# A change to a kernel

A Trainium2 kernel in raw Bass. Each change is traced through the code before it is run; then its result is given, and at the end why.

## The inputs

From the reference program:

~~~python
kernel_name = 'mk_gps_d1_gnn_r8_bff6d9'
~~~

The reference program's inputs, by name, type and shape:

~~~text
x: float32 [384, 1024]
src: int32 [12288]
dst: int32 [12288]
edge_type_5: int32 [12288]
L0_gnn_edge_type_weights: float32 [4]
L0_gnn_wq: float32 [1024, 1024]
L0_gnn_bq: float32 [1024]
L0_gnn_wk: float32 [1024, 1024]
L0_gnn_bk: float32 [1024]
L0_gnn_wv: float32 [1024, 1024]
L0_gnn_bv: float32 [1024]
L0_gnn_wiq: float32 [1024, 1024]
L0_gnn_biq: float32 [1024]
L0_gnn_wik: float32 [1024, 1024]
L0_gnn_bik: float32 [1024]
L0_gnn_wiv: float32 [1024, 1024]
L0_gnn_biv: float32 [1024]
L0_gnn_wo: float32 [1024, 1024]
L0_gnn_bo: float32 [1024]
L0_mix_Wq: float32 [1024, 1024]
L0_mix_bq: float32 [1024]
L0_mix_Wk: float32 [1024, 1024]
L0_mix_bk: float32 [1024]
L0_mix_Wv: float32 [1024, 1024]
L0_mix_bv: float32 [1024]
L0_mix_Wo: float32 [1024, 1024]
L0_mix_bo: float32 [1024]
L0_ffn_base_W: float32 [1024, 1024]
L0_ffn_base_b: float32 [1024]
L0_ffn_disc_mu: float32 [8, 1024]
L0_ffn_disc_sigma: float32 [8, 1024]
L0_ffn_down_W: float32 [8, 1024, 64]
L0_ffn_down_b: float32 [8, 64]
L0_ffn_up_W: float32 [8, 64, 1024]
L0_ffn_up_b: float32 [8, 1024]
L0_ffn_conv_W: float32 [8, 1024, 1024]
L0_ffn_conv_b: float32 [8, 1024]
~~~

## The kernel

This version passes the check below. Parts that the changes do not touch are left out, as marked.

~~~python
from contextlib import ExitStack
import concourse.bass as bass
from concourse import mybir
F32 = mybir.dt.float32
F32R = mybir.dt.float32r
I32 = mybir.dt.int32
U32 = mybir.dt.uint32
ALU = mybir.AluOpType
ACT = mybir.ActivationFunctionType
X = mybir.AxisListType.X
ds = bass.ds
P = 128
N = 384
D = 1024
NT = N // P
KB = D // P
HD = 64
HALF = 512
E = 12288
CH = E // P
CJ = 3
STEPS = CH // CJ
STREAMS = 4
SP_ROWS = P // 2
DEEP = CH // STREAMS
QUARTERS = (1, 2, 3, 0)
DEAD = 262144.0
EXPERTS = 8
R = 64
EPS = 1e-5
SCALE = 1.0 / HD ** 0.5
ABSENT = -1e30
FAINTEST = 1e-30
SLOTS = 3
WARM = 21
FILL = 4
FIRST = 32
QUAD = 32
NQ = P // QUAD
JOBS = 40
SPARE = 4
A_SLOTS = (0, 1, 2, SLOTS + SPARE - 1)
A_USES = [(A_SLOTS[a % 4], a // 4) for a in range(FIRST)]
A_BANKS = (0, 1, 6, 7)
DEPTH = len(A_SLOTS) - 1
def adds(j):
    return j - j // GROUP
def slot_use(r):
    return r % SLOTS, FIRST // 4 + r // SLOTS
V2_JOBS = ((0, 1, 2, 3), (5, 6, 7, 8))
K2_FIRST = 4
GROUP = 4
SHARE = HD // GROUP
def pair_jobs(j):
    first = 9 + 4 * j
    if j == KB - 1:
        return None, first + 1, first, first + 2
    return first, first + 1, first + 2, first + 3
TAIL = [slot_use(JOBS + b) for b in range(23)]
SPARE_FIRST = (0, 0, 0, FIRST // 4)
C_USES = TAIL[:16]
E_USES = [(SLOTS + n, SPARE_FIRST[n]) for n in range(SPARE)] + TAIL[16:20]
V_USES = [(SLOTS + n, SPARE_FIRST[n] + 1) for n in range(SPARE)] + TAIL[20:23] + [(SLOTS, 2)]
BIAS_ROW = 96
def score_bank(h, t):
    return 1 if h and t == NT - 1 else 2 + 3 * h + t
V2_BANKS = ((2, 3, 4), (5, 6, 7))
C_ORDER = (((1, 0), (1, 1), (0, 0), (0, 1), (0, 2), (1, 2), (1, 3), (0, 3)),
           ((1, 0), (1, 1), (1, 2), (1, 3), (0, 0), (0, 1), (0, 2), (0, 3)))
C_BANKS = ((3, 4, 6), (0, 5, 2))
E_BANKS = ((3, 2, 6), (0, 4, 5))
V_BANKS = (1, 7)
LN_BANKS = ((6, 4, 2), (6, 4, 0))
C_ID, C_TRI, C_ONES, C_EIDX, C_ONE, C_ALL = 0, 128, 256, 384, 392, 520
def gps_layer(nc, x, out, weights, conv, down, upT, up_b, down_b, conv_b, disc, bias_cols,
              rows, edge_weights, edge_rows, edge_cols, consts):
    with ExitStack() as ctx:
        def sb(name, shape, dt):
            return ctx.enter_context(nc.sbuf_tensor(name, shape, dt))
        def sem(name):
            return ctx.enter_context(nc.semaphore(name))
        key_dram = nc.dram_tensor("key_dram", [CH, P], F32, kind="Internal").ap()
        turn_dram = [nc.dram_tensor(f"turn{h}", [P, NT * N], F32, kind="Internal").ap() for h in range(2)]
        tables = [nc.dram_tensor(f"table{g}", [N * N, 1], F32, kind="Internal").ap() for g in range(STREAMS)]
# ... lines 85 to 91 left out
        Q2 = sb("Q2", [P, KB, N], F32)
        V2 = sb("V2", [P, KB, N], F32)
        mask = sb("mask", [P, NT, N], F32)
        U = sb("U", [P, 6 * D], F32)
        x_rows = U[:, 0:NT * D].rearrange("p (t d) -> p t d", t=NT)
# ... lines 97 to 128 left out
        def raw_value(j):
            return v2_rows[:, :, j * P:(j + 1) * P] if j else mix_v.rearrange(rows_of_three, t=NT)
        ecol = v2f[:, 1536:1536 + 3 * CH]
        ekey = v2f[:, 1824:1824 + CH]
# ... lines 133 to 140 left out
        nmax = sb("nmax", [P, 2, NT], F32)
        ssum = sb("ssum", [P, 2, NT], F32)
        rsum = sb("rsum", [P, 2, NT], F32)
        tiny = sb("tiny", [P, 32], F32)
        PS = ctx.enter_context(nc.psum_tensor("PS", [P, 8, HALF], F32))
        raw += [V2[:].rearrange("p k n -> p (k n)")[:, n * D:(n + 1) * D] for n in range(3)]
        raw += [mask[:].rearrange("p t n -> p (t n)")[:, 0:D]]
        for part, k_tile, p_tile in ((w_hi, T1[0], probT[0]), (w_lo, T1[1], probT[1])):
            part += [k_tile[:].rearrange("p k n -> p (k n)")[:, n * D:(n + 1) * D] for n in range(3)]
            part += [p_tile[:].rearrange("p t n -> p (t n)")[:, 0:D]]
        row_bo = Q2[:].rearrange("p k n -> p (k n)")[:, 0:2 * D].rearrange("p (r d) -> p r d", r=2)
        k2f = U[:, NT * D:2 * NT * D]
        blank = Q2[:, 0:NT, :]
        nothing = Q2[:, NT:2 * NT, :]
        bias_rows = k2f[BIAS_ROW:BIAS_ROW + 2, 0:D]
        raw_down = k2f[:, D:D + KB * R].rearrange("p (k r) -> p k r", k=KB)
        raw_up = k2f[:, D + 512:D + 512 + KB * R].rearrange("p (k r) -> p k r", k=KB)
        raw_upb = k2f[:, 2 * D:2 * D + KB]
        raw_downb = k2f[:, 2 * D + 8:2 * D + 9]
        h_low = k2f[:, 2 * D + 16:2 * D + 16 + N]
        h_sum = k2f[:, 2 * D + 400:2 * D + 400 + N]
        xn_T = V2[:]
        sq_junk = k2f[:, 2 * D + 16:2 * D + 16 + N]
        sq_junk_act = k2f[:, 2 * D + 400:2 * D + 400 + N]
        t0h = T0[0][:].rearrange("p k n -> p (k n)")
        t0l = T0[1][:].rearrange("p k n -> p (k n)")
        wd = t0h[:, 0:KB * P].rearrange("p (k m) -> p k m", k=KB)
        hT = [t0h[:, D:D + N], t0h[:, D + N:D + 2 * N]]
        aug = [t0l[:, c * D:(c + 1) * D].rearrange("p (k m) -> p k m", k=KB) for c in range(2)]
        pc = [T2[c][:].rearrange("p k n -> p (k n)")[:, 0:D] for c in range(2)]
        disc_in = sb("disc_in", [P, 2, EXPERTS, KB], F32)
        dterm = sb("dterm", [P, 5, EXPERTS, KB], F32)
        moments = sb("moments", [P, 4, KB], F32)
        loss = sb("loss", [P, 5, EXPERTS], F32)
        pick_i = sb("pick_i", [P, 1], I32)
        w_in = [sem(f"w_in{s}") for s in range(SLOTS + SPARE)]
        hi_ready = [sem(f"hi_ready{s}") for s in range(SLOTS + SPARE)]
        lo_ready = [sem(f"lo_ready{s}") for s in range(SLOTS + SPARE)]
        w_used = [sem(f"w_used{s}") for s in range(SLOTS + SPARE)]
        cst_in = sem("cst_in")
        const_in = sem("const_in")
        ew_in = sem("ew_in")
        edges_in = sem("edges_in")
# ... lines 184 to 260 left out
        loss_sum = sem("loss_sum")
        idx_ready = sem("idx_ready")
        small_in = sem("small_in")
        convb_in = sem("convb_in")
        down_hi = sem("down_hi")
        down_ready = sem("down_ready")
        aug_hi = sem("aug_hi")
        aug_ready = sem("aug_ready")
        aug_zero = sem("aug_zero")
        hdown_done = sem("hdown_done")
        hlow_ready = sem("hlow_ready")
        h_step = sem("h_step")
        hT_hi = sem("hT_hi")
        hT_ready = sem("hT_ready")
        pc_hi = sem("pc_hi")
        base_in = sem("base_in")
        pc_zero = sem("pc_zero")
        bias_hi = sem("bias_hi")
        bias_ready = sem("bias_ready")
        pc_ready = sem("pc_ready")
        y_done = sem("y_done")
        y_ready = sem("y_ready")
        stored = sem("stored")
        block = ctx.enter_context(nc.Block())
        @block.sync
        def _(sp):
            def load_weights(slot, use, src):
                sp.wait_ge(lo_ready[slot], use + 1)
                sp.dma_start(raw[slot][:], src).then_inc(w_in[slot], 16)
            for t in range(NT):
                sp.dma_start(x_rows[:, t, 0:HALF], x[t * P:(t + 1) * P, 0:HALF]).then_inc(x_in[t][0], 16)
            sp.wait_ge(x_in[1][0], 16)
            load_weights(*A_USES[0], weights[0])
            sp.wait_ge(x_in[2][0], 16)
            load_weights(*A_USES[1], weights[1])
            sp.dma_start(cst[:, C_TRI:C_ALL], consts[:, C_TRI:C_ALL]).then_inc(cst_in, 16)
            sp.dma_start(erow_i, edge_rows).then_inc(edges_in, 16)
            sp.dma_start(ecol_i, edge_cols).then_inc(edges_in, 16)
            sp.dma_start(bias[:], bias_cols).then_inc(const_in, 16)
            sp.dma_start(disc_in[:], disc).then_inc(const_in, 16)
            load_weights(*A_USES[2], weights[2])
            for a in range(3, FIRST + 2):
                if a < FIRST:
# ... lines 304 to 315 left out
            def blocks_out(j, h):
                sp.wait_ge(block_ready, j * 6 + 3 * h + 3)
                if j:
                    sp.wait_ge(turned_in[h], 64 * j)
                sp.dma_start(turn_dram[h], blocks).then_inc(block_out, 16)
            def turned_back(j, h):
                sp.wait_ge(block_out, 16 * (2 * j + h + 1))
                if h and j:
                    sp.wait_ge(pT_ready, 2 * j)
                for c in range(NQ):
                    sp.dma_start(landing[h][c * QUAD:(c + 1) * QUAD, :].rearrange("j (a y) -> j a y", a=NQ),
                                 turn_dram[h].rearrange("(a j) (c y) -> c j a y", a=NQ, c=NQ)[c]
                                 ).then_inc(turned_in[h], 16)
# ... lines 329 to 339 left out
                load_weights(*slot_use(n + 3), weights[35 + n])
            for b in range(5, 16):
                load_weights(*C_USES[b], weights[72 + b])
                if b == 7:
                    sp.wait_ge(ml_ready, KB)
                    sp.wait_ge(score_read, KB * 6 + 1)
                if 7 <= b < 11:
                    load_weights(*E_USES[(b - 7)], weights[72 + 16 + (b - 7)])
            for e in range(4, 8):
                load_weights(*E_USES[e], weights[72 + 16 + e])
            sp.wait_ge(x2_turned, NT)
            sp.dma_start(bias_rows[0:1, :], rows[2:3, :]).then_inc(base_in, 16)
            sp.wait_ge(idx_ready, 1)
            expert = sp.value_load(pick_i[0:1, 0:1], min_val=0, max_val=EXPERTS - 1)
            sp.dma_start(raw_down, down[ds(expert, 1)].rearrange("a p k r -> (a p) k r")).then_inc(small_in, 16)
            sp.dma_start(raw_up, upT[ds(expert, 1)].rearrange("a p k r -> (a p) k r")).then_inc(small_in, 16)
            sp.dma_start(raw_upb, up_b[ds(expert, 1)].rearrange("a p k -> (a p) k")).then_inc(small_in, 16)
            sp.dma_start(raw_downb[0:R, :], down_b[ds(expert, 1)].rearrange("a r o -> (a r) o")).then_inc(small_in, 16)
            sp.dma_start(bias_rows[1:2, :], conv_b[ds(expert, 1)]).then_inc(convb_in, 16)
            for b, (s, use) in enumerate(V_USES):
                load_weights(s, use, conv[ds(expert * 8 + b, 1)].rearrange("a p n -> (a p) n"))
            for half in range(2):
                c = slice(half * HALF, (half + 1) * HALF)
                for t in range(NT):
                    sp.wait_ge(y_ready, half * NT + t + 1)
                    mine = P if half * NT + t < 2 * NT - 1 else SP_ROWS
                    sp.dma_start(out[t * P:t * P + mine, c], x_rows[0:mine, t, c]).then_inc(stored, 16)
            sp.wait_ge(stored, 16 * (2 * NT + 1))
        @block.gpsimd
        def _(pool):
            def split_lo(slot, use):
                pool.wait_ge(hi_ready[slot], use + 1)
                pool.tensor_tensor(w_lo[slot][:], raw[slot][:], w_hi[slot][:].bitcast(F32),
                                   ALU.subtract).then_inc(lo_ready[slot], 1)
            pool.dma_start(ew[:], edge_weights.partition_broadcast(P)).then_inc(ew_in, 16)
            given = [(lo_ready[s], 1) for s in range(SLOTS + SPARE)] + [
                (w_used[s], 1) for s in range(SLOTS + SPARE)] + [
                (where_ready, 2), (score_read, 1),
                (mixv_ready, 1), (mix_ready, 1), (o_summed, 1)] + [(b, 1) for b in bank_free]
            for n, (s, k) in enumerate(given):
                pool.memset(tiny[:, n:n + 1], 0.0).then_inc(s, k)
            pool.memset(blank, ABSENT).then_inc(blanked, 1)
            pool.memset(nothing, 0.0).then_inc(blanked, 1)
            pool.wait_ge(blanked, 2)
            pool.wait_ge(w_in[A_USES[0][0]], 16)
            for g in QUARTERS:
                pool.dma_start(tables[g].rearrange("(t p n) o -> p t (n o)", t=NT, p=P),
                               nothing if g else blank).then_inc(scattered[g], 16)
            pool.wait_ge(key_calc, 1)
            pool.dma_start(key_dram, erow[:, 0:P]).then_inc(key_out, 16)
            pool.wait_ge(prep, 7)
            pool.wait_ge(scattered[0], 16)
            pool.dma_start(tables[0][::N + 1, :].rearrange("(t p) o -> p (t o)", p=P),
                           ew[:, 3:4].broadcast_to([P, NT]), allow_slow_non_contiguous=True).then_inc(scattered[0], 16)
            for k in range(CH):
                g = QUARTERS[k % STREAMS]
                pool.wait_ge(where_ready, k // CJ + 3)
                pool.wait_ge(scattered[g], 16 * (k // STREAMS + 1 + (g == 0)))
                pool.indirect_dma_start(
                    tables[g], bass.IndirectOffsetOnAxis(ap=where[:, k:k + 1], axis=0),
                    evalue[:, k:k + 1], None, bounds_check=N * N - 1,
                    oob_is_err=False).then_inc(scattered[g], 16)
            for g, into in [(1, later[0]), (2, later[1]), (3, later[2]), (0, mask[:])]:
                pool.wait_ge(scattered[g], 16 * (DEEP + 1 + (g == 0)))
# ... lines 404 to 407 left out
            def mix_lo(j):
                pool.wait_ge(mh_ready, j + 1)
                high, low = (T2[c][:, j, :].rearrange(rows_of_three, t=NT) for c in range(2))
                pool.tensor_tensor(low, raw_value(j), high.bitcast(F32),
                                   ALU.subtract).then_inc(ml_ready, 1)
            def out_lo(j):
                pool.wait_ge(oh_ready, j + 1)
                high, low = (T0[c][:, j, :].rearrange("p (t a i) -> p a t i", t=NT, a=NQ) for c in range(2))
                pool.tensor_tensor(low, attn_o.rearrange("p (a t i) -> p a t i", t=NT, a=NQ), high.bitcast(F32),
                                   ALU.subtract).then_inc(ol_ready, 1)
            def values(j):
                mine = v2_rows[:, :, j * P:(j + 1) * P].rearrange("p t (h d) -> p t h d", h=2)
                pool.wait_ge(v_copied, 2 * NT)
                if j:
                    pool.wait_ge(pv_done, 2 * j)
                pool.tensor_copy(vs[:, :, :, 0:HD], mine).then_inc(vh_ready, 1)
                pool.wait_ge(vh_ready, j + 1)
                pool.tensor_tensor(vs[:, :, :, HD:P], mine, vs[:, :, :, 0:HD].bitcast(F32),
                                   ALU.subtract).then_inc(vs_ready, 1)
# ... lines 427 to 441 left out
            pool.wait_ge(feat_ready, KB // GROUP)
            pool.dma_start(x_rows, x.rearrange("(t p) d -> p t d", p=P)).then_inc(xr_in, 16)
            for j in range(KB - GROUP, KB):
                mix_lo(j)
                pool.wait_ge(ml_ready, j + 1)
            out_lo(KB - 1)
            pool.wait_ge(ol_ready, KB)
            pool.wait_ge(w_used[C_USES[15][0]], C_USES[15][1] + 2)
            pool.memset(t0l[:, 0:2 * D].bitcast(F32), 0.0).then_inc(aug_zero, 1)
            pool.wait_ge(aug_zero, 1)
            pool.memset(hT[0][R:P, :].bitcast(F32), 0.0).then_inc(aug_zero, 1)
            pool.wait_ge(aug_zero, 2)
            pool.memset(hT[1][R:P, :].bitcast(F32), 0.0).then_inc(aug_zero, 1)
            pool.wait_ge(aug_zero, 3)
            pool.memset(hT[0][R:R + 1, :].bitcast(F32), 1.0).then_inc(aug_zero, 1)
            pool.wait_ge(aug_zero, 4)
            pool.memset(hT[0][BIAS_ROW:BIAS_ROW + 2, :].bitcast(F32), 1.0).then_inc(aug_zero, 1)
            pool.wait_ge(aug_zero, 5)
            for part in range(2):
                pool.memset(pc[part][BIAS_ROW:P, :].bitcast(F32), 0.0).then_inc(pc_zero, 1)
                pool.wait_ge(pc_zero, part + 1)
            split_lo(*E_USES[7])
        @block.scalar
        def _(act):
            def split_hi(slot, use):
                act.wait_ge(w_in[slot], use * 16 + 16)
                act.wait_ge(w_used[slot], use + 1)
                act.activation(w_hi[slot][:], raw[slot][:], ACT.Copy).then_inc(hi_ready[slot], 1)
            def guess_rstd(n):
                t = n % NT
                act.wait_ge(var_ready, t + 3)
                act.activation(rstd[:, 1, t:t + 1], rstd[:, 0, t:t + 1], ACT.Sqrt).then_inc(rstd_guess, 1)
            def norm_rows(which, done):
                guess_rstd(NT * which)
                guess_rstd(NT * which + 1)
                act.wait_ge(rstd_ready, 2)
                act.activation(xn_rows[:, 1, :], x_rows[:, 1, :], ACT.Identity, scale=rstd[:, 2, 1:2],
                               bias=rstd[:, 3, 1:2]).then_inc(done, 1)
                guess_rstd(NT * which + 2)
            def turned(t, which=0):
                b = LN_BANKS[which][t]
                return PS[:, b:b + 2, :].rearrange("p b (k n) -> p (b k) n", k=4), slice(t * P, (t + 1) * P)
            for t in range(NT):
                act.dma_start(x_rows[:, t, HALF:D], x[t * P:(t + 1) * P, HALF:D]).then_inc(x_in[t][1], 16)
            act.dma_start(cst[:, 0:C_TRI], consts[:, 0:C_TRI]).then_inc(id_in, 16)
            act.wait_ge(warm_ready, 1)
# ... lines 488 to 490 left out
            act.wait_ge(shift_ready, 1)
            act.activation(xn_rows[:, 0, :], x_rows[:, 0, :], ACT.Identity, scale=rstd[:, 2, 0:1],
                           bias=rstd[:, 3, 0:1]).then_inc(xn_first, 1)
            act.wait_ge(var_ready, 2)
            act.activation(rstd[:, 1, 1:NT], rstd[:, 0, 1:NT], ACT.Sqrt).then_inc(rstd_guess, 1)
            for t in range(NT):
                act.wait_ge(xt_turned, t + 1)
                banks, r = turned(t)
                ks = slice(0, 4 if t == 2 else KB)
                act.activation(xT[0][:, ks, r], banks[:, ks, :], ACT.Copy).then_inc(xt_hi, 1)
                if t == 0:
                    split_hi(*A_USES[0])
# ... lines 503 to 510 left out
            for a in range(FIRST):
# ... lines 512 to 519 left out
                act.activation(Q2[:, j, :] if m == 3 else [T0, T1, T2][m][0][:, j, :],
                               PS[:, A_BANKS[a % 4], 0:N], ACT.Identity,
                               bias=bias[:, a:a + 1]).then_inc(bank_free[a % 4] if m == 3 else evac_hi, 1)
                if a == KB:
                    act.wait_ge(cst_in, 16)
                    act.activation(head_ones[:], cst[:, C_ONES:C_ONES + P], ACT.Copy).then_inc(aprep, 1)
            def v2_out(half):
                slot, use = slot_use(V2_JOBS[half][3])
                for t in range(NT):
                    if half and t < NT - 1:
                        act.wait_ge(v_tile, t + 1)
                    else:
                        act.wait_ge(w_used[slot], use + 2)
                    act.activation(v2_rows[:, t, half * HALF:(half + 1) * HALF], PS[:, V2_BANKS[half][t], :],
                                   ACT.Copy).then_inc(v_copied, 1)
            def k2_hi(j, r):
                slot, use = slot_use(r)
                act.wait_ge(w_used[slot], use + 2)
                act.activation(k_part[0], PS[:, 0, 0:N], ACT.Identity,
                               bias=bias[:, 4 * KB + j:4 * KB + j + 1]).then_inc(kh_ready, 1)
            def q2_hi(j):
                if j:
                    act.wait_ge(score_done, 6 * j)
                act.activation(q_part[0][:], Q2[:, j, :], ACT.Copy).then_inc(qh_ready, 1)
            for r in range(9):
                if r < 8:
# ... lines 546 to 555 left out
            def turned_hi(j, h):
                act.wait_ge(turned_in[h], 64 * (j + 1))
                act.wait_ge(pv_done, 2 * j + h)
                act.activation(probT[0][:].rearrange("p m (a x) -> p a m x", a=NQ),
                               landing[h].rearrange("p (a m x) -> p a m x", a=NQ, m=NT),
                               ACT.Copy).then_inc(pT_hi, 1)
            def pair(j):
                rk, rq, rm, rv = pair_jobs(j)
                last = j == KB - 1
                ahead = [slot_use(9 + 4 * j + n) for n in range(1, 5)]
                def exps(h):
                    act.wait_ge(nmax_ready, j * 2 + (h + 1))
                    for t in range(NT):
                        act.activation(prob[:, h, t, :], prob[:, h, t, :], ACT.Exp, bias=nmax[:, h, t:t + 1],
                                       scale=SCALE, accum_out=ssum[:, h, t:t + 1]).then_inc(exp_done, 1)
                def normalise(h):
                    act.wait_ge(recip_done, j * 2 + (h + 1))
                    for t in range(NT):
                        act.activation(prob[:, h, t, :], prob[:, h, t, :], ACT.Copy,
                                       scale=rsum[:, h, t:t + 1]).then_inc(prob_ready, 1)
                def square(dst, bank, n, r):
                    slot, use = slot_use(r)
                    act.wait_ge(w_used[slot], use + 2)
                    act.activation(dst, PS[:, bank, 0:N], ACT.Square,
                                   bias=bias[:, n * KB + j:n * KB + j + 1]).then_inc(sq_done, 1)
# ... lines 581 to 615 left out
                if j % GROUP == GROUP - 1:
                    act.wait_ge(feat_added, adds(j))
                    act.activation(feat[0].rearrange(rows_of_three, t=NT), feat_sum, ACT.Copy).then_inc(feat_hi, 1)
                turned_hi(j, 0)
                mix_value(j, rv)
                if j:
                    out_hi(j - 1)
            def mix_value(j, rv):
                slot, use = slot_use(rv)
                act.wait_ge(w_used[slot], use + 2)
                act.wait_ge(vs_ready, j + 1)
                act.activation(raw_value(j), PS[:, 1, 0:N].rearrange(rows_of_three, t=NT), ACT.Identity,
                               bias=bias[:, 8 * KB + j:8 * KB + j + 1]).then_inc(mixv_ready, 1)
            def pv_copy(j, h):
                act.wait_ge(pv_done, j * 2 + (h + 1))
                if j and h == 0:
                    act.wait_ge(ol_ready, j)
                rows_in_psum = slice(64 * (1 - h), 64 * (1 - h) + 64)
                act.activation(attn_o[64 * h:64 * h + 64, :], PS[rows_in_psum, 7, 0:N],
                               ACT.Copy).then_inc(pv_copied, 1)
            def mix_hi(j):
                act.wait_ge(mix_ready, j + 2)
                act.activation(T2[0][:, j, :].rearrange(rows_of_three, t=NT), raw_value(j),
                               ACT.Copy).then_inc(mh_ready, 1)
            def out_hi(j):
                act.wait_ge(o_summed, j * 2 + 3)
                act.activation(T0[0][:, j, :].rearrange("p (t a i) -> p a t i", t=NT, a=NQ),
                               attn_o.rearrange("p (a t i) -> p a t i", t=NT, a=NQ), ACT.Copy).then_inc(oh_ready, 1)
            for j in range(KB):
                pair(j)
# ... lines 646 to 654 left out
            def x2_high(t):
                act.wait_ge(x2_turned, t + 1)
                banks, r = turned(t, 1)
                act.activation(xT[0][:, :, r], banks, ACT.Copy).then_inc(x2_hi, 1)
            def x2_copy(t):
                act.wait_ge(x2_done, t + 1)
                banks, r = turned(t, 1)
                act.activation(xn_T[:, :, r], banks, ACT.Copy).then_inc(x2_copied, 1)
            act.wait_ge(pv_done, 2 * KB)
            for b in range(5, 16):
# ... lines 665 to 683 left out
            act.wait_ge(x2_copied, NT)
            for k in range(3, KB):
                if k > 3:
                    act.wait_ge(moment_sq, k - 3)
                act.activation(sq_junk_act, xn_T[:, k, :], ACT.Square,
                               accum_out=moments[:, 1, k:k + 1]).then_inc(moment_sq, 1)
            split_hi(*E_USES[7])
            for b in range(5):
                split_hi(*V_USES[b])
            act.wait_ge(hdown_done, 1)
            act.activation(h_low[0:R, :], PS[R:2 * R, 7, 0:N], ACT.Copy).then_inc(hlow_ready, 1)
            split_hi(*V_USES[5])
            act.wait_ge(h_step, 2)
            act.activation(hT[0][0:R, :], h_sum[0:R, :], ACT.Copy).then_inc(hT_hi, 1)
            split_hi(*V_USES[6])
            split_hi(*V_USES[7])
            for half in range(2):
                slot, use = V_USES[4 * half + 3]
                act.wait_ge(w_used[slot], use + 2)
                act.activation(pc[0][0:BIAS_ROW, half * HALF:(half + 1) * HALF], PS[0:BIAS_ROW, V_BANKS[half], :],
                               ACT.Copy).then_inc(pc_hi, 1)
            act.wait_ge(y_ready, 2 * NT)
            act.dma_start(out[2 * P + SP_ROWS:3 * P, HALF:D], x_rows[SP_ROWS:P, NT - 1, HALF:D]).then_inc(stored, 16)
        @block.vector
        def _(dve):
            normed = [0]
            def step(ins):
                normed[0] += 1
                ins.then_inc(norm_step, 1)
                dve.wait_ge(norm_step, normed[0])
            def half_stats(t, c):
                dve.bn_stats(stats[:, t, c, :], x_rows[:, t, c * HALF:(c + 1) * HALF]).then_inc(norm_step, 1)
                normed[0] += 1
            def row_stats(t):
                dve.wait_ge(norm_step, normed[0])
                step(dve.bn_aggr(mv[:, t, :], stats[:, t, :, :].rearrange("p c s -> p (c s)")))
                dve.tensor_scalar(rstd[:, 0, t:t + 1], mv[:, t, 1:2], EPS, None, ALU.add).then_inc(var_ready, 1)
            def row_norm(which, t, done):
                v, y, z, m = (rstd[:, c, t:t + 1] for c in range(4))
                dve.wait_ge(rstd_guess, t + 3)
                step(dve.reciprocal(y, y))
                step(dve.tensor_tensor(z, y, y, ALU.mult))
                step(dve.tensor_tensor(z, z, v, ALU.mult))
                step(dve.tensor_scalar(z, z, -0.5, 1.5, ALU.mult, ALU.add))
                step(dve.tensor_tensor(z, z, y, ALU.mult))
                dve.scalar_tensor_tensor(out=m, in0=mv[:, t, 0:1], scalar=-1.0, in1=z,
                                         op0=ALU.mult, op1=ALU.mult).then_inc(rstd_ready, 1)
                if which or t != 1:
                    dve.tensor_scalar(xn_rows[:, t, :], x_rows[:, t, :], mv[:, t, 0:1], z,
                                      ALU.subtract, ALU.mult).then_inc(done, 1)
            def turned(t, which=0):
                b = LN_BANKS[which][t]
                return PS[:, b:b + 2, :].rearrange("p b (k n) -> p (b k) n", k=4), slice(t * P, (t + 1) * P)
            dve.memset(w_lo[2][:, 0:P + HALF].bitcast(F32), 0.0).then_inc(warm_ready, 1)
            def first_stats(t):
                for c in range(2):
                    dve.wait_ge(x_in[t][c], 16)
                    half_stats(t, c)
            def first_var(ts):
                dve.wait_ge(norm_step, normed[0])
                for t in ts:
                    dve.bn_aggr(mv[:, t, :], stats[:, t, :, :].rearrange("p c s -> p (c s)")).then_inc(norm_step, 1)
                normed[0] += len(ts)
                dve.wait_ge(norm_step, normed[0])
                c = slice(ts[0], ts[-1] + 1)
                dve.tensor_scalar(rstd[:, 0, c], mv[:, c, 1], EPS, None, ALU.add).then_inc(var_ready, 1)
            def first_roots(ts, guess):
                c = slice(ts[0], ts[-1] + 1)
                v, y, z = (rstd[:, n, c] for n in range(3))
                dve.wait_ge(rstd_guess, guess)
                step(dve.reciprocal(y, y))
                step(dve.tensor_tensor(z, y, v, ALU.mult))
                step(dve.scalar_tensor_tensor(out=z, in0=z, scalar=-0.5, in1=y, op0=ALU.mult, op1=ALU.mult))
                step(dve.scalar_tensor_tensor(out=z, in0=z, scalar=1.5, in1=y, op0=ALU.add, op1=ALU.mult))
# ... lines 758 to 769 left out
            def split_weights(slot, use):
                dve.wait_ge(hi_ready[slot], use + 1)
                dve.tensor_tensor(w_lo[slot][:], raw[slot][:], w_hi[slot][:].bitcast(F32),
                                  ALU.subtract).then_inc(lo_ready[slot], 1)
# ... lines 774 to 794 left out
            dve.scalar_tensor_tensor(out=erow[:, 0:P], in0=erow[:, 0:P], scalar=float(N), in1=erow[:, P:2 * P],
                                     op0=ALU.mult, op1=ALU.add).then_inc(key_calc, 1)
            split_weights(*A_USES[1])
            dve.wait_ge(aprep, 2)
            dve.tensor_tensor(ew[:], ew_t[:, 0:4], ew_t[:, 4:8], ALU.add).then_inc(prep, 1)
            dve.wait_ge(prep, 6)
            dve.tensor_scalar(ew[:], ew[:], 1.0 / SCALE, FAINTEST, ALU.mult, ALU.max).then_inc(prep, 1)
            src_c, dst_c, type_c = (ecol[:, c * CH:(c + 1) * CH] for c in range(3))
            dve.scalar_tensor_tensor(out=ekey[:], in0=src_c, scalar=float(N), in1=dst_c,
                                     op0=ALU.mult, op1=ALU.add).then_inc(prep, 1)
            dve.wait_ge(prep, 8)
            dve.wait_ge(cst_in, 16)
# ... lines 807 to 811 left out
            for w in range(1, 5):
                dve.wait_ge(prep, 12 + w)
                dve.tensor_tensor(typed[0], typed[0], typed[w], ALU.add).then_inc(prep, 1)
            dve.wait_ge(prep, 17)
            for a in range(2, DEPTH + 1):
                split_weights(*A_USES[a])
            def job(a):
# ... lines 819 to 829 left out
                dve.scalar_tensor_tensor(out=where[:, these], in0=dup[:, these], scalar=DEAD,
                                         in1=ekey[:, these], op0=ALU.mult,
                                         op1=ALU.add).then_inc(where_ready, 1)
                if 0 < a < FIRST + 2 - DEPTH:
                    split_weights(*(A_USES[a + DEPTH] if a + DEPTH < FIRST else slot_use(a + DEPTH - FIRST)))
# ... lines 835 to 841 left out
            def flat(table):
                return table.rearrange("p t n -> p (t n)")
            def fold_table(g):
                dve.wait_ge(table_in[0], 16)
                dve.wait_ge(table_in[g], 16)
                if g > 1:
                    dve.wait_ge(mask_step, g - 1)
                dve.copy_predicated(flat(later[0]), flat(later[g]).bitcast(U32), flat(later[g])).then_inc(mask_step, 1)
            def merge_tables():
                dve.wait_ge(first_mask_in, 16)
                dve.wait_ge(mask_step, STREAMS - 2)
                dve.copy_predicated(flat(mask[:]), flat(later[0]).bitcast(U32), flat(later[0])).then_inc(mask_step, 1)
                dve.wait_ge(mask_step, STREAMS - 1)
# ... lines 855 to 867 left out
            def k2_lo(j):
                dve.wait_ge(kh_ready, j + 1)
                dve.scalar_tensor_tensor(out=k_part[1], in0=PS[:, 0, 0:N],
                                         scalar=bias[:, 4 * KB + j:4 * KB + j + 1], in1=k_part[0].bitcast(F32),
                                         op0=ALU.add, op1=ALU.subtract).then_inc(kl_ready, 1)
            def q2_lo(j):
                dve.wait_ge(qh_ready, j + 1)
                dve.tensor_tensor(q_part[1][:], Q2[:, j, :], q_part[0][:].bitcast(F32),
                                  ALU.subtract).then_inc(ql_ready, 1)
# ... lines 877 to 887 left out
            def pv_sum(j, h):
                r = slice(64 * h, 64 * h + 64)
                dve.wait_ge(pv_copied, j * 2 + (h + 1))
                dve.scalar_tensor_tensor(out=attn_o[r, :], in0=PS[r, 7, 0:N],
                                         scalar=bias[r, 5 * KB + j:5 * KB + j + 1], in1=attn_o[r, :],
                                         op0=ALU.add, op1=ALU.add).then_inc(o_summed, 1)
            def turned_lo(j, h):
                dve.wait_ge(pT_hi, 2 * j + h + 1)
                dve.tensor_tensor(probT[1][:].rearrange("p m (a x) -> p a m x", a=NQ),
                                  landing[h].rearrange("p (a m x) -> p a m x", a=NQ, m=NT),
                                  probT[0][:].rearrange("p m (a x) -> p a m x", a=NQ).bitcast(F32),
                                  ALU.subtract).then_inc(pT_ready, 1)
            def pair(j):
# ... lines 901 to 915 left out
                def reciprocals(h):
                    dve.wait_ge(exp_done, j * 6 + (3 * h + 3))
                    dve.reciprocal(rsum[:, h, :], ssum[:, h, :]).then_inc(recip_done, 1)
                def turn_blocks(h):
                    dve.wait_ge(block_out, 16 * (2 * j + h))
                    for t in range(NT):
                        dve.wait_ge(prob_ready, j * 6 + 3 * h + t + 1)
                        dve.transpose(blocks.rearrange("p (c m t i) -> p t m c i", c=NQ, m=NT, t=NT)[:, t],
                                      prob[:, h, t, :].rearrange("p (m c i) -> p m c i", m=NT, c=NQ)
                                      ).then_inc(block_ready, 1)
# ... lines 926 to 943 left out
                dve.wait_ge(sq_done, 2 * j + 2)
                dve.tensor_tensor(sq_q, sq_q, sq_k, ALU.add).then_inc(sq_summed, 1)
                if j:
                    pv_sum(j - 1, 1)
                if j % GROUP:
# ... lines 949 to 951 left out
                    dve.tensor_tensor(feat_sum, feat_sum, sq_q.rearrange(rows_of_three, t=NT),
                                      ALU.add).then_inc(feat_added, 1)
                split_weights(*ahead[3])
                if j % GROUP == GROUP - 1:
# ... lines 956 to 973 left out
            def add_rows(r):
                if r:
                    dve.wait_ge(res_ready, r * NT)
                for t in range(NT):
                    dve.tensor_tensor(x_rows[:, t, :], x_rows[:, t, :], row_bo[:, r, :], ALU.add).then_inc(res_ready, 1)
            def add_sums(half, t):
                c = slice(half * HALF, (half + 1) * HALF)
                if half and t < NT - 1:
                    dve.wait_ge(c_done, t + 1)
                else:
                    slot, use = C_USES[8 * half + 7]
                    dve.wait_ge(w_used[slot], use + 2)
                dve.tensor_tensor(x_rows[:, t, c], PS[:, C_BANKS[half][t], :], x_rows[:, t, c],
                                  ALU.add).then_inc(x2_ready, 1)
            def x2_low(t):
                dve.wait_ge(x2_hi, t + 1)
                banks, r = turned(t, 1)
                dve.tensor_tensor(xT[1][:, :, r], banks, xT[0][:, :, r].bitcast(F32),
                                  ALU.subtract).then_inc(x2_done, 1)
# ... lines 993 to 1021 left out
            dve.wait_ge(x2_copied, NT)
            dve.tensor_reduce(moments[:, 0, :], xn_T, X, ALU.add).then_inc(moment_done, 1)
            for k in range(3):
                if k:
# ... lines 1026 to 1029 left out
            def lstep(ins):
                ls[0] += 1
                ins.then_inc(loss_step, 1)
                dve.wait_ge(loss_step, ls[0])
# ... lines 1034 to 1063 left out
            def split_p(half):
                c = slice(half * HALF, (half + 1) * HALF)
                dve.wait_ge(pc_hi, half + 1)
                dve.tensor_tensor(pc[1][0:BIAS_ROW, c], PS[0:BIAS_ROW, V_BANKS[half], :],
                                  pc[0][0:BIAS_ROW, c].bitcast(F32), ALU.subtract).then_inc(pc_ready, 1)
            split_weights(*V_USES[0])
            dve.wait_ge(convb_in, 16)
            dve.wait_ge(base_in, 16)
            dve.wait_ge(pc_zero, 2)
            dve.tensor_copy(pc[0][BIAS_ROW:BIAS_ROW + 2, :], bias_rows).then_inc(bias_hi, 1)
            dve.wait_ge(bias_hi, 1)
            dve.tensor_tensor(pc[1][BIAS_ROW:BIAS_ROW + 2, :], bias_rows,
                              pc[0][BIAS_ROW:BIAS_ROW + 2, :].bitcast(F32), ALU.subtract).then_inc(bias_ready, 1)
            for b in (1, 2, 3):
                split_weights(*V_USES[b])
            dve.wait_ge(hlow_ready, 1)
            dve.tensor_tensor(h_sum[0:R, :], PS[0:R, 7, 0:N], h_low[0:R, :], ALU.add).then_inc(h_step, 1)
            dve.wait_ge(h_step, 1)
            dve.tensor_scalar(h_sum[0:R, :], h_sum[0:R, :], raw_downb[0:R, :], 0.0, ALU.add, ALU.max).then_inc(h_step, 1)
            split_weights(*V_USES[4])
            split_weights(*V_USES[5])
            dve.wait_ge(hT_hi, 1)
            dve.tensor_tensor(hT[1][0:R, :], h_sum[0:R, :], hT[0][0:R, :].bitcast(F32), ALU.subtract).then_inc(hT_ready, 1)
            split_weights(*V_USES[6])
            split_weights(*V_USES[7])
            split_p(0)
            split_p(1)
            def final_rows(half):
                c = slice(half * HALF, (half + 1) * HALF)
                for t in range(NT):
                    dve.wait_ge(y_done, half * NT + t + 1)
                    dve.tensor_tensor(x_rows[:, t, c], PS[:, E_BANKS[half][t], :], x_rows[:, t, c],
                                      ALU.add).then_inc(y_ready, 1)
            final_rows(0)
            final_rows(1)
        @block.tensor
        def _(pe):
            def turn(t, turned, which=0, halves=False):
                for k in range(KB):
                    last = pe.transpose(PS[:, LN_BANKS[which][t] + k // 4, (k % 4) * P:(k % 4 + 1) * P],
                                        xn_rows[:, t, k * P:(k + 1) * P], ident)
                    if halves and k == 3:
                        last.then_inc(turned, 1)
                last.then_inc(turned, 1)
            def column_job(slot, use, src, bank):
                o = PS[:, bank, 0:N]
                pe.wait_ge(hi_ready[slot], use + 1)
                for part in range(2):
                    for k in range(KB):
                        pe.matmul(o, w_hi[slot][:, k * P:(k + 1) * P], src[part][:, k, :],
                                  start=(k == 0 and part == 0), stop=False)
                pe.wait_ge(lo_ready[slot], use + 2)
                for k in range(KB):
                    wl = w_lo[slot][:, k * P:(k + 1) * P]
                    last = pe.matmul(o, wl, src[0][:, k, :], start=False, stop=(k == KB - 1))
                last.then_inc(w_used[slot], 1)
            def rows_of(bank, src, weights_in, part, slot, kp, k2, t, start, stop):
                return pe.matmul(bank, src[part][:, 2 * kp + k2, t * P:(t + 1) * P],
                                 weights_in[slot][:, k2 * HALF:(k2 + 1) * HALF], start=start, stop=stop)
            def row_block(slot, use, src, banks, kp, first, final=False):
                pe.wait_ge(hi_ready[slot], use + 1)
                for part in range(2):
                    for k2 in range(2):
                        for t in range(NT):
                            rows_of(banks[t], src, w_hi, part, slot, kp, k2, t,
                                    first and part == 0 and k2 == 0, False)
                pe.wait_ge(lo_ready[slot], use + 2)
                for k2 in range(2):
                    for t in range(NT):
                        last = rows_of(banks[t], src, w_lo, 0, slot, kp, k2, t, False, final and k2 == 1)
                last.then_inc(w_used[slot], 1)
            def row_tile(bank, src, t, kp, uses, first, final):
                lasts = []
                for n, (slot, use) in enumerate(uses):
# ... lines 1138 to 1162 left out
            def first_part(r, ks):
                for k in ks:
                    pe.matmul(PS[:, A_BANKS[0], r], w_hi[A_SLOTS[0]][:, k * P:(k + 1) * P],
                              xT[0][:, k, r], start=(r.start == 0 and k == 0), stop=False)
            def whole_part(a, wide, part, start, stop):
                for k in range(KB):
                    last = pe.matmul(PS[:, A_BANKS[a], 0:N], wide[A_SLOTS[a]][:, k * P:(k + 1) * P],
                                     xT[part][:, k, :], start=(start and k == 0), stop=(stop and k == KB - 1))
                return last
# ... lines 1172 to 1184 left out
            pe.wait_ge(lo_ready[A_SLOTS[0]], 2)
            whole_part(0, w_lo, 0, False, True).then_inc(w_used[A_SLOTS[0]], 1)
            whole_part(1, w_hi, 1, False, False)
            pe.wait_ge(lo_ready[A_SLOTS[1]], 2)
            whole_part(1, w_lo, 0, False, True).then_inc(w_used[A_SLOTS[1]], 1)
            for a in range(2, FIRST):
                pe.wait_ge(bank_free[a % 4], a // 4 + 1)
# ... lines 1192 to 1222 left out
            def pv(j, h):
                pe.wait_ge(pT_ready, j * 2 + (h + 1))
                pe.wait_ge(vs_ready, j + 1)
                pe.wait_ge(o_summed, j * 2 + (h + 1))
                for m in range(NT):
                    for part in range(2):
                        last = pe.matmul(PS[:, 7, 0:N], vs[:, m, h, :], probT[part][:, m, :],
                                         start=(m == 0 and part == 0), stop=(m == NT - 1 and part == 1))
                last.then_inc(pv_done, 1)
            def coefficients(j):
                pe.wait_ge(feat_hi, j // GROUP + 1)
                pe.matmul(PS[:, 0, 0:N], head_ones[:], feat[0], start=True, stop=False)
                pe.wait_ge(feat_ready, j // GROUP + 1)
                pe.matmul(PS[:, 0, 0:N], head_ones[:], feat[1], start=False, stop=True).then_inc(coeff_done, 1)
            pe.wait_ge(aprep, 3)
            for j in range(KB):
# ... lines 1239 to 1267 left out
            for half in range(2):
                banks = [PS[:, b, :] for b in C_BANKS[half]]
                uses = C_USES[8 * half:8 * half + 8]
                for b in range(half == 0, 5 if half else 8):
                    mixer, kp = C_ORDER[half][b]
                    pe.wait_ge(ml_ready if mixer else ol_ready, 2 * kp + 2)
                    row_block(*uses[b], T2 if mixer else T0, banks, kp, b == 0, b == 7)
                    if half == 0 and b in (1, 2):
                        pv(KB - 1, b - 1)
            pe.wait_ge(ol_ready, KB)
            for t in range(NT):
                lasts = row_tile(banks[t], T0, t, 1, uses[5:8], False, True)
                if t < NT - 1:
                    lasts[2].then_inc(c_done, 1)
# ... lines 1282 to 1285 left out
                last.then_inc(w_used[slot], 1)
            pe.wait_ge(x2n_ready, 2)
            turn(1, x2_turned, 1)
            for t in range(NT):
                pe.wait_ge(x2_done, t + 1)
                if t == NT - 1:
                    pe.wait_ge(x2_copied, 1)
                lasts = row_tile(PS[:, E_BANKS[0][t], :], xT, t, 0, E_USES[0:4], True, False)
                if t == 0:
                    pe.wait_ge(x2n_ready, 3)
                    turn(2, x2_turned, 1)
            for (slot, use), last in zip(E_USES[0:4], lasts):
                last.then_inc(w_used[slot], 1)
            pe.wait_ge(x2_copied, NT)
            for b in range(4):
                row_block(*E_USES[4 + b], xT, [PS[:, n, :] for n in E_BANKS[1]], b, b == 0)
                if b == 0:
                    pe.wait_ge(cst_in, 16)
                    pe.wait_ge(loss_step, 7)
                    pe.matmul(PS[:, 7, 0:EXPERTS], ones_f32, loss[:, 0, :], start=True, stop=True).then_inc(loss_sum, 1)
            def y_sums(half):
                c = slice(half * HALF, (half + 1) * HALF)
                pe.wait_ge(pc_ready, half + 1)
                for t in range(NT):
                    r = slice(t * P, (t + 1) * P)
                    o = PS[:, E_BANKS[half][t], :]
                    pe.matmul(o, hT[0][:, r], pc[0][:, c], start=False, stop=False)
                    pe.matmul(o, hT[1][:, r], pc[0][:, c], start=False, stop=False)
                    pe.matmul(o, hT[0][:, r], pc[1][:, c], start=False, stop=True).then_inc(y_done, 1)
            def x_down():
                pe.wait_ge(down_ready, 1)
                for k in range(KB):
                    for part in range(2):
                        last = pe.matmul(PS[:, 7, 0:N], wd[:, k, :], xT[part][:, k, :],
                                         start=(k == 0 and part == 0), stop=(k == KB - 1 and part == 1))
                last.then_inc(hdown_done, 1)
            x_down()
            pe.wait_ge(aug_ready, 2)
            for b, (s, use) in enumerate(V_USES):
                half, kp = b // 4, b % 4
                o = PS[:, V_BANKS[half], :]
                if b == 4:
                    pe.wait_ge(h_step, 1)
                pe.wait_ge(hi_ready[s], use + 1)
                for k2 in range(2):
                    for part in range(2):
                        pe.matmul(o, aug[part][:, 2 * kp + k2, :], w_hi[s][:, k2 * HALF:(k2 + 1) * HALF],
                                  start=(kp == 0 and k2 == 0 and part == 0), stop=False)
                pe.wait_ge(lo_ready[s], use + 2)
                for k2 in range(2):
                    last = pe.matmul(o, aug[0][:, 2 * kp + k2, :], w_lo[s][:, k2 * HALF:(k2 + 1) * HALF],
                                     start=False, stop=(kp == 3 and k2 == 1))
                last.then_inc(w_used[s], 1)
            pe.wait_ge(hT_ready, 1)
# ... lines 1340 to 1342 left out
def columns(w):
    return w.reshape(KB, P, KB, P).transpose(2, 1, 0, 3).reshape(KB, P, D)
def halves(w):
    return w.reshape(4, 2, P, 2, HALF).transpose(3, 0, 2, 1, 4).reshape(8, P, D)
def kernel(**inputs):
    import numpy as np
# ... lines 1349 to 1351 left out
    first = [columns(a["gnn_" + n].T) for n in ("wq", "wk", "wv", "wiq")]
# ... lines 1353 to 1395 left out
    args = {k: nc.dram_tensor(k, v.shape, mybir.dt.from_np(v.dtype), kind="ExternalInput").ap()
            for k, v in arrays.items()}
    out = nc.dram_tensor("out", (N, D), F32, kind="ExternalOutput").ap()
# ... lines 1399 to 1402 left out
~~~

## The check

Each version is built for the chip and then run in the instruction-level simulator with its race detector on. The run must end, and the outputs must be finite and agree with the reference within bounds. A version can fail by a data race, a semaphore race, a deadlock, NaN or inf, wrong values, a read of memory that it has not written, or a refusal by the build. The simulator fills memory that was never written with NaN and refuses most reads of bytes that still belong to an earlier tile.

## Change 1, to the kernel above

~~~diff
--- before.py
+++ after.py
@@ -21,7 +21,7 @@
 CJ = 3
 STEPS = CH // CJ
 STREAMS = 4
-SP_ROWS = P // 2
+PIECE = HALF // 2
 DEEP = CH // STREAMS
 QUARTERS = (1, 2, 3, 0)
 DEAD = 262144.0
@@ -159,6 +159,7 @@
         raw_downb = k2f[:, 2 * D + 8:2 * D + 9]
         h_low = k2f[:, 2 * D + 16:2 * D + 16 + N]
         h_sum = k2f[:, 2 * D + 400:2 * D + 400 + N]
+        y_copy = Q2[:].rearrange("p k n -> p (k n)")[:, 2 * D:2 * D + HALF]
         xn_T = V2[:]
         sq_junk = k2f[:, 2 * D + 16:2 * D + 16 + N]
         sq_junk_act = k2f[:, 2 * D + 400:2 * D + 400 + N]
@@ -279,6 +280,8 @@
         bias_ready = sem("bias_ready")
         pc_ready = sem("pc_ready")
         y_done = sem("y_done")
+        y_copied = sem("y_copied")
+        y_pooled = sem("y_pooled")
         y_ready = sem("y_ready")
         stored = sem("stored")
         block = ctx.enter_context(nc.Block())
@@ -358,13 +361,19 @@
             sp.dma_start(bias_rows[1:2, :], conv_b[ds(expert, 1)]).then_inc(convb_in, 16)
             for b, (s, use) in enumerate(V_USES):
                 load_weights(s, use, conv[ds(expert * 8 + b, 1)].rearrange("a p n -> (a p) n"))
-            for half in range(2):
-                c = slice(half * HALF, (half + 1) * HALF)
-                for t in range(NT):
-                    sp.wait_ge(y_ready, half * NT + t + 1)
-                    mine = P if half * NT + t < 2 * NT - 1 else SP_ROWS
-                    sp.dma_start(out[t * P:t * P + mine, c], x_rows[0:mine, t, c]).then_inc(stored, 16)
-            sp.wait_ge(stored, 16 * (2 * NT + 1))
+            def store(t, c):
+                sp.dma_start(out[t * P:(t + 1) * P, c], x_rows[:, t, c]).then_inc(stored, 16)
+            for t in (1, 2):
+                sp.wait_ge(y_ready, t)
+                store(t, slice(0, HALF))
+            sp.wait_ge(y_pooled, 1)
+            store(0, slice(0, HALF))
+            for t in range(2):
+                sp.wait_ge(y_ready, t + 3)
+                store(t, slice(HALF, D))
+            sp.wait_ge(y_ready, 5)
+            store(2, slice(HALF, HALF + PIECE))
+            sp.wait_ge(stored, 16 * 7)
         @block.gpsimd
         def _(pool):
             def split_lo(slot, use):
@@ -461,6 +470,8 @@
                 pool.memset(pc[part][BIAS_ROW:P, :].bitcast(F32), 0.0).then_inc(pc_zero, 1)
                 pool.wait_ge(pc_zero, part + 1)
             split_lo(*E_USES[7])
+            pool.wait_ge(y_copied, 1)
+            pool.tensor_tensor(x_rows[:, 0, 0:HALF], y_copy, x_rows[:, 0, 0:HALF], ALU.add).then_inc(y_pooled, 1)
         @block.scalar
         def _(act):
             def split_hi(slot, use):
@@ -702,8 +713,10 @@
                 act.wait_ge(w_used[slot], use + 2)
                 act.activation(pc[0][0:BIAS_ROW, half * HALF:(half + 1) * HALF], PS[0:BIAS_ROW, V_BANKS[half], :],
                                ACT.Copy).then_inc(pc_hi, 1)
-            act.wait_ge(y_ready, 2 * NT)
-            act.dma_start(out[2 * P + SP_ROWS:3 * P, HALF:D], x_rows[SP_ROWS:P, NT - 1, HALF:D]).then_inc(stored, 16)
+            act.wait_ge(y_done, 1)
+            act.activation(y_copy, PS[:, E_BANKS[0][0], :], ACT.Copy).then_inc(y_copied, 1)
+            act.wait_ge(y_ready, 6)
+            act.dma_start(out[2 * P:3 * P, HALF + PIECE:D], x_rows[:, 2, HALF + PIECE:D]).then_inc(stored, 16)
         @block.vector
         def _(dve):
             normed = [0]
@@ -1088,14 +1101,18 @@
             split_weights(*V_USES[7])
             split_p(0)
             split_p(1)
-            def final_rows(half):
-                c = slice(half * HALF, (half + 1) * HALF)
-                for t in range(NT):
-                    dve.wait_ge(y_done, half * NT + t + 1)
-                    dve.tensor_tensor(x_rows[:, t, c], PS[:, E_BANKS[half][t], :], x_rows[:, t, c],
-                                      ALU.add).then_inc(y_ready, 1)
-            final_rows(0)
-            final_rows(1)
+            def final_rows(done, half, t, own):
+                c = slice(half * HALF + own.start, half * HALF + own.stop)
+                dve.wait_ge(y_done, done)
+                dve.tensor_tensor(x_rows[:, t, c], PS[:, E_BANKS[half][t], own], x_rows[:, t, c],
+                                  ALU.add).then_inc(y_ready, 1)
+            whole = slice(0, HALF)
+            final_rows(2, 0, 1, whole)
+            final_rows(3, 0, 2, whole)
+            final_rows(4, 1, 0, whole)
+            final_rows(5, 1, 1, whole)
+            final_rows(6, 1, 2, slice(0, PIECE))
+            final_rows(7, 1, 2, slice(PIECE, HALF))
         @block.tensor
         def _(pe):
             def turn(t, turned, which=0, halves=False):
@@ -1304,14 +1321,17 @@
                     pe.wait_ge(loss_step, 7)
                     pe.matmul(PS[:, 7, 0:EXPERTS], ones_f32, loss[:, 0, :], start=True, stop=True).then_inc(loss_sum, 1)
             def y_sums(half):
-                c = slice(half * HALF, (half + 1) * HALF)
                 pe.wait_ge(pc_ready, half + 1)
                 for t in range(NT):
                     r = slice(t * P, (t + 1) * P)
-                    o = PS[:, E_BANKS[half][t], :]
-                    pe.matmul(o, hT[0][:, r], pc[0][:, c], start=False, stop=False)
-                    pe.matmul(o, hT[1][:, r], pc[0][:, c], start=False, stop=False)
-                    pe.matmul(o, hT[0][:, r], pc[1][:, c], start=False, stop=True).then_inc(y_done, 1)
+                    wide = PIECE if half and t == NT - 1 else HALF
+                    for first in range(0, HALF, wide):
+                        c = slice(half * HALF + first, half * HALF + first + wide)
+                        o = PS[:, E_BANKS[half][t], first:first + wide]
+                        pe.matmul(o, hT[0][:, r], pc[0][:, c], start=False, stop=False)
+                        pe.matmul(o, hT[1][:, r], pc[0][:, c], start=False, stop=False)
+                        pe.matmul(o, hT[0][:, r], pc[1][:, c], start=False,
+                                  stop=(first + wide == HALF)).then_inc(y_done, 1)
             def x_down():
                 pe.wait_ge(down_ready, 1)
                 for k in range(KB):
~~~

### Trace

1. The diff, hunk by hunk.
- Constants: `SP_ROWS` goes, `PIECE = HALF // 2` = 256 comes.
- New view `y_copy`: flat `Q2` columns 2048:2560, [128, 512] fp32.
- New semaphores `y_copied`, `y_pooled`.
- SP: the stores of `out` are reordered; waits on `y_ready`, `y_pooled`, and `stored` >= 16 * 7.
- Pool: waits `y_copied`, adds `y_copy` into `x_rows[:, 0, 0:HALF]`, increments `y_pooled`.
- ACT: waits `y_done` >= 1, copies bank `E_BANKS[0][0]` = 3 into `y_copy`; its store becomes columns 768:1024 of rows 256:384.
- DVE: `final_rows` is called six times, waiting on `y_done` 2 to 7; the last two calls read halves of bank `E_BANKS[1][2]` = 5.
- PE: `y_sums` splits half 1, t = 2 into two 256-column pieces, each incrementing `y_done`.

2. The count of `y_done`. The calls of `y_sums` are in lines 1340 to 1342, left out; the waits of the old `final_rows` (1 to 6 in the order half 0, half 1) give the numbering used here. `wide` is 512 except for half 1, t = 2.
- Half 0: t = 0 bank 3, value 1; t = 1 bank 2, value 2; t = 2 bank 6, value 3.
- Half 1: t = 0 bank 0, value 4; t = 1 bank 4, value 5.
- Half 1, t = 2: `first` = 0 writes `PS[:, 5, 0:256]` with `c` = 512:768, value 6; `first` = 256 writes `PS[:, 5, 256:512]` with `c` = 768:1024, value 7.

The Trainium skill, TensorE: Matmul & The Clock Gate, states that matmuls start and end in program order, so each value names one group. The largest wait is 7, which is reached.

3. Do the split matmuls accumulate correctly? All have `start=False`, and `row_block(*E_USES[4 + b], ...)` with `b == 0` opened banks 0, 4, 5 over their full 512 columns, setting their written-bits. No printed `start=True` matmul touches bank 5 afterwards: `x_down` uses bank 7 and `V_BANKS` is (1, 7). Each piece therefore adds onto its partial sum. The `stop` flag is False on the first piece and True on the second, so at `y_done` = 6 the group on bank 5 is still open.

4. The counts of `y_ready` and `stored`. DVE increments: 1 for (t 1, 0:512), 2 for (t 2, 0:512), 3 for (t 0, 512:1024), 4 for (t 1, 512:1024), 5 for (t 2, 512:768), 6 for (t 2, 768:1024). SP waits 1 and stores t 1, waits 2 and stores t 2, waits `y_pooled` and stores t 0, waits 3 and 4 for t 0 and t 1 of half 1, waits 5 for 512:768. ACT waits 6 for 768:1024. Each wait matches its producer. SP issues 2 + 1 + 2 + 1 = 6 stores and ACT 1, so `stored` reaches 112 = 16 * 7, the only wait on it. The seven stores cover 384 × 1024 exactly once.

5. Is there a wait cycle? ACT waits on `y_done` 1 after both `pc_hi` increments. PE's half 0 needs `pc_ready` 1, from `split_p(0)`, which needs only `pc_hi` 1. Pool waits `y_copied` after its last older instruction, `split_lo(*E_USES[7])`. ACT's `y_ready` 6 comes from DVE, which waits on PE alone. Every wait has a producer that does not depend on the waiter.

6. `y_copy`: who writes it, and is it free? `Q2` is 8 × 384 = 3072 columns flat, so 2048:2560 is in bounds, and it begins where `row_bo` (0:2048) ends. ACT writes all 512 columns before Pool reads them, ordered by `pool.wait_ge(y_copied, 1)`. Older users of those bytes are `Q2[:, 5, :]` and `Q2[:, 6, :]` (columns 1920:2688) and `nothing` (1152:2304). `q2_lo` read them before `ql_ready`, and `nothing` was read by the table fills counted on `scattered`. The reads by `q2_lo` belong to the attention phase; the consuming lines in `pair` and `scores` are left out and are not judged.

7. ACT's read of bank 3. After value 1 PE writes banks 2, 6, 0, 4, 5 only. DVE's calls now skip (half 0, t 0), and `split_p` reads banks 1 and 7. Bank 3 has ACT as its only user after `act.wait_ge(y_done, 1)`. The source is fp32 PSUM and the destination fp32 SBUF, both legal for ScalarE.

8. Pool's add. Both inputs and the output are SBUF, 128 partitions, so no PSUM operand reaches GpSimd. The last printed writer of `x_rows[:, 0, 0:HALF]` is DVE (`add_rows`, `add_sums`). Is Pool ordered after DVE's earlier accesses? Pool waits `y_copied`, which follows `y_done` 1, which follows `pe.wait_ge(pc_ready, 1)`, incremented by DVE in `split_p(0)`, far later in DVE's stream. The calls of `add_rows` are in left-out lines, but none stands among the printed lines after `split_p(0)`. DVE's concurrent writes are t 1, t 2 and columns 512 up, all disjoint bytes. SP's store of that region waits on `y_pooled`.

9. Bank 5. Can DVE read it while PE still writes it? `final_rows(6, 1, 2, slice(0, PIECE))` runs `dve.wait_ge(y_done, 6)` and then reads `PS[:, 5, 0:256]` on all 128 partitions. On PE, right after the matmul that makes `y_done` 6, the loop's trip `first` = 256 issues three matmuls into `PS[:, 5, 256:512]`. There is no wait between the trips: `pe.wait_ge(pc_ready, half + 1)` stands outside both loops, and PE never waits on `y_ready`. The increment that releases the DVE read therefore comes just as PE continues writing the same bank, on the same four quadrants.

10. Do disjoint columns save it? The Trainium skill, PSUM — Partial Sum Buffer, states that two engines on one bank and quadrant at once raise `PSUM_COLLISION` whether they touch the same bytes or different columns, that colliding reads mostly return wrong data, and that guards must go by bank, not by address. The only event ordered after the second piece is `y_done` 7, and the first read waits for 6. The second read, `final_rows(7, ...)`, is properly ordered after every PE write. The first is not: a DVE read of bank 5 and three PE writes to bank 5 have no order between them.

11. Removed waits. The old `dve.wait_ge(y_done, 6)` stood after the last write of bank 5; the same number now stands mid-bank, which is the fault of step 9. The old wait on value 1 moved to ACT. `SP_ROWS` has no printed use left.

12. Weighing. Counts, coverage, bounds and engine legality close in steps 2 to 8. The missing order on bank 5 exists on every schedule, since no semaphore chain links that read to the last three matmuls. A lesser possibility is an objection to reading a bank whose group is still open (step 3), which lands on the same instruction. The forecast is a PSUM bank conflict at `final_rows(6, 1, 2, slice(0, PIECE))`, reported as a data race; a pass would need the detector to track PSUM by address only.

Verdict before the run: it fails with a data race (chance of passing: 12 in 100).

### Result

The version failed with a data race.

~~~text
PsumBankConflict: PSUM bank conflict (core 0): DVE READ(PS) and the earlier PE WRITE(PS) both use PSUM bank 5, partitions 0-31, and nothing orders them: the earlier instruction is PE instruction #2523 and engine DVE is only synchronized with PE instructions through #2520.
Prior Instruction I-6291 :  PE Matmult out=[dt.float32@PS_set+2816:[[4096, 128], [1, 256]]] in=[dt.float32r@T2_lo_set+768:[[3072, 128], [1, 256]], dt.float32r@T0_hi_set+1280:[[3072, 128], [1, 128]]] start_tensor_calc=False stop_tensor_calc=True tile_size=(128, 128) tile_position=(0, 0)  update:S[y_done]++1
Current Instruction I-3367 : DVE TensorTensor wait:S[y_done]>=6 out=[dt.float32@U_set+2560:[[6144, 128], [1, 256]]] in=[dt.float32@PS_set+2560:[[4096, 128], [1, 256]], dt.float32@U_set+2560:[[6144, 128], [1, 256]]] op=AluOpType.add  update:S[y_ready]++1
~~~

## Trying a fix

Step 9 found it. PE #2523 is the last matmul of the second piece (PS_set+2816 = 5 * 512 + 256); DVE reads PS_set+2560 after `y_done` 6, synchronized only through #2520. The read must wait for 7, the count after bank 5's last write.

~~~diff
--- before.py
+++ after.py
@@ -1112,5 +1112,5 @@
             final_rows(4, 1, 0, whole)
             final_rows(5, 1, 1, whole)
-            final_rows(6, 1, 2, slice(0, PIECE))
+            final_rows(7, 1, 2, slice(0, PIECE))
             final_rows(7, 1, 2, slice(PIECE, HALF))
         @block.tensor
~~~

Both reads of bank 5 now follow the seventh increment, which PE makes on its last write there. The counts of `y_ready` and `stored` stay, as do the two matmul pieces, both DVE pieces, their two stores and the ACT and Pool path. The remaining risks are an objection to the first piece's `stop=False`, and a race over `y_copy` with an unprinted user of `Q2`. Neither looks likely. Chance of passing: 91 in 100.

The patched version passed the check.

The run confirms that waiting for `y_done` 7 orders the first read after bank 5's last write; the patched version was not run on a chip. This cures the fault. It gives up the overlap of that read with the second piece's matmuls, which sharing one bank rules out; the split adds and stores stay. Incrementing `y_done` only after the second piece, with both waits at 6, would order the reads equally.

## Why change 1 failed

The rule comes from the Trainium skill, PSUM — Partial Sum Buffer: two engines must be kept apart by bank and quadrant, even on disjoint columns. In the original kernel `dve.wait_ge(y_done, half * NT + t + 1)` protected the read, since its value for half 1, t = 2 was raised by the last matmul into the bank.

A chip would be harmed too: by that page, overlapping accesses raise `PSUM_COLLISION` (status 1004) and the reader mostly gets wrong data (not run on a chip).

The trace in hindsight. Steps 9 and 10 decided it and hold.

Steps 2 and 7 rested on the left-out calls of `y_sums`; the message and the passing run agree with that numbering. Step 6 left the older users of the `y_copy` bytes unjudged. The patched version keeps `y_copy` and its users as they were and passes, so the check found no race there, though the left-out lines remain unseen.

The lesser doubt of step 12, reading a bank whose group is still open, is not what the message reports. The patched version leaves `stop=False` on the first piece and passes, with both reads now after the second piece's `stop=True`; no run tested an ordered read of the open group.

To carry over. When a matmul output is split into column pieces inside one PSUM bank so that evacuation can start early, check that each reader is ordered against every matmul into that bank and quadrant, not just against those into its own columns: the reader waits for the matmul, or the tensor engine waits for the reader before it issues the matmul.
